# A change to a kernel

A Trainium2 kernel in raw Bass. Each change is traced through the code before it is run; then its result is given, and at the end why.

## The inputs

From the reference program:

~~~python
kernel_name = 'mk_flamingo_gated_d4_seqx_r4_9e7516'
~~~

The reference program's inputs, by name, type and shape:

~~~text
x: float32 [8, 112, 1024]
ctx_4096: float32 [8, 375, 1024]
g_xattn: float32 [4]
g_ffn: float32 [4]
L0_xattn_Wq: float32 [1536, 1024]
L0_xattn_Wk: float32 [384, 1024]
L0_xattn_Wv: float32 [384, 1024]
L0_xattn_Wo: float32 [1024, 1536]
L0_ffn_qweight: int8 [1024, 1024]
L0_ffn_wparams: float32 [1024]
L0_ffn_bias: float32 [1024]
L1_xattn_Wq: float32 [1024, 1024]
L1_xattn_bq: float32 [1024]
L1_xattn_Wk: float32 [1024, 1024]
L1_xattn_bk: float32 [1024]
L1_ffn_Wq: float32 [64, 1024]
L1_ffn_Wr: float32 [48, 64]
L1_ffn_aux_keys: float32 [256, 64]
L1_ffn_aux_values: float32 [256, 1024]
L1_ffn_Wvd: float32 [64, 1024]
L1_ffn_Wvu: float32 [1024, 64]
L1_ffn_Wu1: float32 [256, 1024]
L1_ffn_bu1: float32 [256]
L1_ffn_Wu2: float32 [1, 256]
L1_ffn_bu2: float32 [1]
L1_ffn_gate_w1: float32 []
L1_ffn_gate_bias: float32 []
L1_ffn_log_rel: float32 [256]
L2_xattn_Wq: float32 [1024, 1024]
L2_xattn_Wk: float32 [1024, 256]
L2_xattn_Wv: float32 [1024, 256]
L2_xattn_Wo: float32 [1024, 1024]
L2_ffn_w_gate_up: float32 [8192, 1024]
L2_ffn_w_down: float32 [1024, 4096]
L3_xattn_affine_w: float32 [16]
L3_xattn_affine_b: float32 [1]
L3_ffn_gate_w: float32 [8, 1024]
L3_ffn_lora_A: float32 [8, 64, 1024]
L3_ffn_lora_B: float32 [8, 1024, 64]
~~~

## The kernel

This version passes the check below. Parts that the changes do not touch are left out, as marked.

~~~python
from contextlib import ExitStack
import concourse.bass as bass
from concourse import mybir
F32 = mybir.dt.float32
BF16 = mybir.dt.bfloat16
FP8 = mybir.dt.float8e4
I8 = mybir.dt.int8
U32 = mybir.dt.uint32
ALU = mybir.AluOpType
ACT = mybir.ActivationFunctionType
AX = mybir.AxisListType.X
B, Q, D = 8, 112, 1024
CTX = 375
P = 128
KC = D // P
PAIRS = B // 2
# ... lines 17 to 24 left out
        self.full = [ctx.enter_context(nc.semaphore(f"bank_full{k}")) for k in range(8)]
        self.free = [ctx.enter_context(nc.semaphore(f"bank_free{k}")) for k in range(8)]
        self.used = [0] * 8
class Turns:
    def __init__(self, banks, order, rounds):
        self.banks, self.at, self.per = banks, {}, [0] * 8
        for name, k in order:
            self.at[name] = (k, self.per[k])
            self.per[k] += 1
        self.start = list(banks.used)
        for k in range(8):
            banks.used[k] += rounds * self.per[k]
    def tile(self, name):
        return self.banks.tile[self.at[name][0]]
    def full(self, name):
        return self.banks.full[self.at[name][0]]
    def free(self, name):
        return self.banks.free[self.at[name][0]]
    def count(self, name, turn):
        k, n = self.at[name]
        return turn * self.per[k] + (self.start[k] + n + 1)
class Scope:
# ... lines 47 to 50 left out
    def sb(self, name, shape, dt=F32):
        return self.ctx.enter_context(self.nc.sbuf_tensor(f"{self.stage}_{name}", shape, dt))
# ... lines 53 to 63 left out
        self.identb = s.sb("identb", [P, P], BF16)
# ... lines 65 to 91 left out
def stream_x(sp, x, x_in, x_out, x_loaded, x_done, x_stored):
    for s in range(2):
        sp.dma_start(x[:, s, :], x_in[s]).then_inc(x_loaded[s], 16)
    def store(b, p, s):
        sp.wait_ge(x_done, b + 1)
        sp.dma_start(x_out[b], x[:, s, :]).then_inc(x_stored[s], 16)
        sp.wait_ge(x_stored[s], p * 16 + 16)
# ... lines 99 to 152 left out
class Nearest:
# ... lines 154 to 204 left out
    def store(self, eng, b):
        t0, n = self.tiles[0], len(self.tiles)
        eng.wait_ge(self.rank_ready, b + 1)
        eng.dma_start(self.ranks[b][:, t0:t0 + n, :].rearrange("p t k -> p (t k)"), self.rank[:].rearrange("p t a k -> p (t a k)"))\
           .then_inc(self.rank_stored, 16)
# ... lines 210 to 220 left out
def quantised_ffn(nc, C, banks, gate, x_in, x_out, qweightT, wparams, bias):
    QMAX = 127.0
    with ExitStack() as ctx:
        s_ = Scope(nc, ctx, "qffn")
# ... lines 225 to 239 left out
        x_loaded = [s_.sem(f"x_loaded{i}") for i in range(2)]
        x_stored = [s_.sem(f"x_stored{i}") for i in range(2)]
        z_loaded = [s_.sem(f"z_loaded{i}") for i in range(2)]
        z_ready, q_free, y_free = s_.sem("z_ready"), s_.sem("q_free"), s_.sem("y_free")
        q_ready, qT_ready, y_ready, x_done = s_.sem("q_ready"), s_.sem("qT_ready"), s_.sem("y_ready"), s_.sem("x_done")
        part_done = s_.sem("part_done")
        rows_scaled = s_.sem("rows_scaled")
        turns = Turns(banks, [(("T", s), s) for s in range(2)]
                      + [(("y", s, n), 2 + 2 * s + n) for s in range(2) for n in range(2)], PAIRS)
# ... lines 249 to 329 left out
        def _(pool):
# ... lines 331 to 336 left out
            with pool.Fori(0, PAIRS) as p:
                for s in range(2):
# ... lines 339 to 343 left out
                    pool.tensor_tensor(x[:, s, :], x[:, s, :], y[:, s, :], ALU.add).then_inc(x_done, 1)
                    pool.wait_ge(x_done, p * 2 + (s + 1))
                    pool.sem_inc(y_free, 1)
def turn_rows(pe, C, turns, src, name, s, p, n=2):
# ... lines 348 to 354 left out
def copy_turned(act, turns, dst, name, s, p, ready, n=2):
# ... lines 356 to 361 left out
def project(pe, turns, lhsT, w, name, s, p, n=2):
# ... lines 363 to 369 left out
def plain_attention(nc, C, banks, gate, x_in, x_out, A, nearest):
    SCALE = float(D) ** -0.5
    with ExitStack() as ctx:
        s_ = Scope(nc, ctx, "plain")
# ... lines 374 to 385 left out
        x_loaded = [s_.sem(f"x_loaded{i}") for i in range(2)]
        x_stored = [s_.sem(f"x_stored{i}") for i in range(2)]
        z_loaded = [s_.sem(f"z_loaded{i}") for i in range(2)]
        ctx_loaded = [s_.sem(f"ctx_loaded{i}") for i in range(2)]
        ctx_free = [s_.sem(f"ctx_free{i}") for i in range(2)]
        z_ready, zT_ready, q_ready, qT_ready, t_ready, tT_ready = (
            s_.sem(n) for n in ("z_ready", "zT_ready", "q_ready", "qT_ready", "t_ready", "tT_ready"))
        max_ready, probs_ready, pT_ready, x_done = (
            s_.sem(n) for n in ("max_ready", "probs_ready", "pT_ready", "x_done"))
# ... lines 395 to 398 left out
        turns = Turns(banks, order, PAIRS)
        block = ctx.enter_context(nc.Block())
        @block.sync
        def _(sp):
            for s in range(2):
                sp.dma_start(z[:, s, :], x_in[s]).then_inc(z_loaded[s], 16)
# ... lines 405 to 420 left out
        def _(pe):
            pe.wait_ge(wq_loaded, 16)
            with pe.Fori(0, PAIRS) as p:
# ... lines 424 to 429 left out
                for s in range(2):
                    pe.wait_ge(q_ready, p * 2 + (s + 1))
# ... lines 432 to 497 left out
        def _(dve):
            for s in range(2):
                dve.sem_inc(ctx_free[s], 1)
# ... lines 501 to 503 left out
            def pair(p, last):
                for s in range(2):
                    points.begin(dve, p * 2 + s, s, p)
                for s in range(2):
                    for i in range(2 - s):
                        points.sort(dve, p * 2, 0, 2 * s + i)
                    for h in range(2):
# ... lines 511 to 513 left out
                        dve.tensor_tensor(q[:, s, c], turns.tile(t)[0:Q, :], bq[:, c], ALU.add).then_inc(turns.free(t), 1)
                    dve.drain().then_inc(q_ready, 1)
# ... lines 516 to 523 left out
                for s in range(2):
# ... lines 525 to 531 left out
                    dve.tensor_scalar(nmax[:, s, :], total[:, s, :], qbk[:, s, :], SCALE, ALU.add, ALU.mult).then_inc(max_ready, 1)
# ... lines 533 to 544 left out
                for s in range(2):
                    dve.wait_ge(x_loaded[s], p * 16 + 16)
                    for h in range(2):
# ... lines 548 to 550 left out
                        dve.scalar_tensor_tensor(out=x[:, s, c], in0=turns.tile(t)[0:Q, :], scalar=coef[:, s, :],
                                                 in1=x[:, s, c], op0=ALU.mult, op1=ALU.add).then_inc(turns.free(t), 1)
                    dve.drain().then_inc(x_done, 1)
                    dve.drain().then_inc(ctx_free[s], 1)
            every_pair(dve, pair)
def memory_ffn(nc, C, banks, gate, x_in, x_out, A):
    BOT, RDIM, NSLOT, HU = 64, 48, 256, 256
    TAU_LOW, TAU_HIGH, EARLY_EXIT = 0.5, 2.0, 0.05
    with ExitStack() as ctx:
        s_ = Scope(nc, ctx, "mem")
# ... lines 561 to 581 left out
        x_loaded = [s_.sem(f"x_loaded{i}") for i in range(2)]
        x_stored = [s_.sem(f"x_stored{i}") for i in range(2)]
        z_loaded = [s_.sem(f"z_loaded{i}") for i in range(2)]
# ... lines 585 to 588 left out
        max_ready, w_ready, wT_ready, v_ready, x_done = (
            s_.sem(n) for n in ("max_ready", "w_ready", "wT_ready", "v_ready", "x_done"))
        prep = Turns(banks, [("lsum", 0), ("rk", 1), ("av", 2)], 1)
        turns = Turns(banks, [(("zT", s, h), 2 * s + h) for s in range(2) for h in range(2)]
                      + [("query", 4), ("hid", 5), ("rq", 6), ("learned", 7)]
                      + [(("scores", s), s) for s in range(2)] + [(("wT", s), 2 + s) for s in range(2)] + [("v", 4)]
                      + [(("o", s, h), (5, 6, 7, 0)[2 * s + h]) for s in range(2) for h in range(2)], PAIRS)
# ... lines 596 to 602 left out
        def _(sp):
            with sp.Fori(0, PAIRS) as p:
                for s in range(2):
                    sp.wait_ge(pre_free[s], p + 1)
                    sp.dma_start(x[:, s, :], x_in[p * 2 + s]).then_inc(pre_loaded[s], 16)
            for s in range(2):
                sp.wait_ge(pre_free[s], PAIRS + 1)
            for s in range(2):
                sp.dma_start(z[:, s, :], x_in[s]).then_inc(z_loaded[s], 16)
# ... lines 612 to 729 left out
        def _(dve):
            for s in range(2):
                dve.sem_inc(pre_free[s], 1)
# ... lines 733 to 751 left out
            dve.sem_inc(lsum_ready, 1)
# ... lines 753 to 760 left out
            def pair(p, last):
# ... lines 762 to 764 left out
                for s in range(2):
                    dve.wait_ge(x_loaded[s], p * 16 + 16)
                    dve.scalar_tensor_tensor(out=x[:, s, :], in0=z[:, s, :], scalar=gc, in1=x[:, s, :], op0=ALU.mult, op1=ALU.add)
                dve.drain()
                for s in range(2):
                    t = ("zT", s, 1)
                    dve.wait_ge(turns.full(t), turns.count(t, p))
                    dve.sem_inc(z_free, 1)
# ... lines 773 to 816 left out
                for s in range(2):
                    for h in range(2):
# ... lines 819 to 821 left out
                        dve.scalar_tensor_tensor(out=x[:, s, c], in0=turns.tile(t)[0:Q, :], scalar=coef[:, s:s + 1],
                                                 in1=x[:, s, c], op0=ALU.mult, op1=ALU.add).then_inc(turns.free(t), 1)
                    dve.drain().then_inc(x_done, 1)
            every_pair(dve, pair)
def experts_ffn(nc, C, banks, gate, x_in, x_out, A):
    NE, RANK = 8, 64
    R = NE * RANK
    with ExitStack() as ctx:
        s_ = Scope(nc, ctx, "moe")
# ... lines 831 to 837 left out
        h, hT = s_.sb("h", [Q, 2, R]), s_.sb("hT", [P, 2, R // P, Q])
        norm = Norm(s_, 2)
        w_loaded = s_.sem("w_loaded")
        x_loaded = [s_.sem(f"x_loaded{i}") for i in range(2)]
        x_stored = [s_.sem(f"x_stored{i}") for i in range(2)]
        z_loaded = [s_.sem(f"z_loaded{i}") for i in range(2)]
        z_ready, zT_ready, max_ready, prob_ready, h_ready, hT_ready, x_done, numbered = (
            s_.sem(n) for n in ("z_ready", "zT_ready", "max_ready", "prob_ready", "h_ready", "hT_ready", "x_done", "numbered"))
        turns = Turns(banks, [(("zT", s, i), 4 * s + i) for s in range(2) for i in range(2)]
                      + [((n, s), 4 * s + i) for n, i in (("gate", 2), ("h", 3)) for s in range(2)]
                      + [(("hT", s, 0), 4 * s) for s in range(2)]
                      + [(("o", s, i), 4 * s + 1 + i) for s in range(2) for i in range(2)], PAIRS)
# ... lines 850 to 852 left out
        def _(sp):
            for s in range(2):
                sp.dma_start(z[:, s, :], x_in[s]).then_inc(z_loaded[s], 16)
# ... lines 856 to 903 left out
        def _(dve):
# ... lines 905 to 907 left out
            def pair(p, last):
# ... lines 909 to 943 left out
                for s in range(2):
                    dve.wait_ge(x_loaded[s], p * 16 + 16)
                    for i in range(2):
# ... lines 947 to 949 left out
                        dve.tensor_tensor(x[:, s, c], turns.tile(t)[0:Q, :], x[:, s, c], ALU.add).then_inc(turns.free(t), 1)
                    dve.drain().then_inc(x_done, 1)
            every_pair(dve, pair)
def latent_attention(nc, C, banks, gate, x_in, x_out, A, nearest):
    H, KV, HD = 16, 4, 96
    G = H // KV
    S = CTX + Q
# ... lines 957 to 960 left out
    with ExitStack() as ctx:
        s_ = Scope(nc, ctx, "latent")
# ... lines 963 to 965 left out
        hT = s_.sb("hT", [P, KC, S])
# ... lines 967 to 975 left out
        x_loaded = [s_.sem(f"x_loaded{i}") for i in range(2)]
        x_stored = [s_.sem(f"x_stored{i}") for i in range(2)]
        hT_free, ctx_loaded = s_.sem("hT_free"), s_.sem("ctx_loaded")
        z_ready, zT_ready, v_ready, kT_ready, q_ready, qT_ready = (
            s_.sem(n) for n in ("z_ready", "zT_ready", "v_ready", "kT_ready", "q_ready", "qT_ready"))
        max_ready, probs_ready, pT_ready, heads_done, o_ready, oT_ready, y_ready, x_done = (
            s_.sem(n) for n in ("max_ready", "probs_ready", "pT_ready", "heads_done", "o_ready", "oT_ready", "y_ready", "x_done"))
# ... lines 983 to 993 left out
        turns = Turns(banks, order, B)
        block = ctx.enter_context(nc.Block())
        @block.sync
        def _(sp):
            def load_x(b, s):
                sp.dma_start(x[:, s, :], x_in[b]).then_inc(x_loaded[s], 16)
            def load_rest(b):
                sp.wait_ge(hT_free, b + 1)
                sp.dma_start(hT[:, :, 0:CTX], A["ctxT"][b].rearrange("(k p) n -> p k n", p=P)).then_inc(ctx_loaded, 16)
                points.load(sp, b, 0)
            with sp.Fori(0, PAIRS) as p:
                for s in range(2):
                    sp.wait_ge(x_stored[s], p * 16 + 16)
                    load_x(p * 2 + s, s)
                    load_rest(p * 2 + s)
            for s in range(2):
                sp.wait_ge(x_stored[s], 16 * PAIRS + 16)
            points.stored(sp)
        @block.gpsimd
        def _(pool):
            for s in range(2):
                pool.sem_inc(x_stored[s], 16)
# ... lines 1016 to 1019 left out
            with pool.Fori(0, PAIRS) as p:
                for s in range(2):
                    pool.wait_ge(y_ready, p * 2 + (s + 1))
                    pool.tensor_tensor(x[:, s, :], x[:, s, :], y[:], ALU.add).then_inc(x_done, 1)
        @block.tensor
        def _(pe):
# ... lines 1026 to 1031 left out
            def sequence(b):
# ... lines 1033 to 1045 left out
                for i in range(4):
                    t = ("qT", i)
                    pe.wait_ge(q_ready, b * 3 + min(3, (i * 4 * HD + 4 * HD - 1) // 512 + 1))
# ... lines 1049 to 1096 left out
        def _(act):
            with act.Fori(0, PAIRS) as p:
                for s in range(2):
# ... lines 1100 to 1115 left out
                    for i in range(3):
                        empty(("q", i), q[:, i * 512:(i + 1) * 512], turns.tile(("q", i))[0:Q, :], scale=SCALE)
                        act.drain().then_inc(q_ready, 1)
                    act.sem_inc(hT_free, 1)
# ... lines 1120 to 1140 left out
                    act.wait_ge(x_done, b + 1)
                    act.dma_start(x_out[b], x[:, s, :]).then_inc(x_stored[s], 16)
        @block.vector
        def _(dve):
            dve.sem_inc(hT_free, 1)
            points.credits(dve)
            with dve.Fori(0, PAIRS) as p:
                for s in range(2):
                    b = p * 2 + s
                    dve.wait_ge(x_loaded[s], p * 16 + 16)
# ... lines 1151 to 1187 left out
def grouped_attention(nc, C, banks, gate, x_in, x_out, A, wall, scales, codes):
# ... lines 1189 to 1191 left out
    with ExitStack() as ctx:
        s_ = Scope(nc, ctx, "grouped")
# ... lines 1194 to 1210 left out
        x_loaded = [s_.sem(f"x_loaded{i}") for i in range(2)]
        x_stored = [s_.sem(f"x_stored{i}") for i in range(2)]
        ctx_loaded = [s_.sem(f"ctx_loaded{i}") for i in range(2)]
        ctx_free = [s_.sem(f"ctx_free{i}") for i in range(2)]
        z_ready, zT_ready, v_ready, q_ready, qT_ready = (
            s_.sem(n) for n in ("z_ready", "zT_ready", "v_ready", "q_ready", "qT_ready"))
        last_ready = s_.sem("last_ready")
        passed = s_.sem("passed")
        max_ready, exp_ready, sum_ready, probs_ready, pT_ready, heads_done, oT_ready, x_done = (
            s_.sem(n) for n in ("max_ready", "exp_ready", "sum_ready", "probs_ready", "pT_ready", "heads_done", "oT_ready", "x_done"))
# ... lines 1221 to 1233 left out
        turns = Turns(banks, order, B)
# ... lines 1235 to 1245 left out
        def _(sp):
# ... lines 1247 to 1249 left out
            for s in range(2):
                sp.dma_start(x[:, s, :], x_in[s]).then_inc(x_loaded[s], 16)
# ... lines 1252 to 1254 left out
            def sequence(p, s, last):
                for n in range(3):
                    slot, turn, u = unit(p, s, n)
                    sp.wait_ge(code_ready, p * 6 + (3 * s + n + 1))
                    sp.dma_start(codes[u], code[:, slot, :].bitcast(U32)).then_inc(code_stored[slot], 16)
                    sp.dma_start(scales[u], scale[:, slot, :]).then_inc(code_stored[slot], 16)
                more = not isinstance(p, int)
                if more:
                    sp.wait_ge(ctx_free[s], p + 1)
                    sp.dma_start(cT[:, s], A["ctxT"][p * 2 + (s + 2)].rearrange("(k p) n -> p k n", p=P)).then_inc(ctx_loaded[s], 16)
                sp.wait_ge(x_done, p * 2 + (s + 1))
                sp.dma_start(x_out[p * 2 + s], x[:, s, :]).then_inc(x_stored[s], 16)
                sp.wait_ge(x_stored[s], p * 16 + 16)
                if more:
                    sp.dma_start(x[:, s, :], x_in[p * 2 + (s + 2)]).then_inc(x_loaded[s], 16)
            every(sp, sequence)
            for i in range(2):
                sp.wait_ge(code_stored[i], 32 * 3 * PAIRS + 32)
        @block.tensor
        def _(pe):
# ... lines 1275 to 1280 left out
            def turned(p, s, n, first, last):
                for i in range(first, last):
                    t = ("w", n, i)
                    pe.wait_ge(rounded_ready, (p * 6 + (3 * s + n)) * 4 + (i + 1))
                    pe.wait_ge(turns.free(t), turns.count(t, p * 2 + s))
                    o = turns.tile(t)[:].bitcast(BF16)
                    for k in range(KC):
                        mm = pe.transpose(o[:, k * P:(k + 1) * P], rounded[:, i % 2, k * P:(k + 1) * P], C.identb[:])
                    mm.then_inc(turns.full(t), 1)
            with pe.Fori(0, PAIRS) as p:
                for s in range(2):
# ... lines 1292 to 1308 left out
                    pe.wait_ge(q_ready, b + 1)
# ... lines 1310 to 1313 left out
                    for step in range(QUADS + 3):
                        m = step
                        if m < QUADS:
                            for j in range(4):
                                t = ("S", m, j)
                                r = slice(j * HD, (j + 1) * HD)
# ... lines 1320 to 1352 left out
        def _(act):
            for i in range(2):
                act.sem_inc(code_stored[i], 32)
            norm.root(act, 0, 0)
            def sequence(p, s, last):
                b = p * 2 + s
                def coded(n, first, last):
                    slot, turn, _ = unit(p, s, n)
                    if first == 0:
                        act.wait_ge(code_stored[slot], turn * 32 + 32)
                    for i in range(first, last):
                        t = ("w", n, i)
                        act.wait_ge(turns.full(t), turns.count(t, b))
                        act.sem_inc(passed, 1)
                        o = code[:, slot, :].rearrange("p (k i c) -> p k i c", i=4, c=P)[:, :, i, :] if n < 2 else \
                            code[:, slot, i * D:(i + 1) * D].rearrange("p (k c) -> p k c", c=P)
                        act.copy(o, turns.tile(t)[:].bitcast(BF16).rearrange("p (k c) -> p k c", c=P), saturate=False)\
# ... lines 1370 to 1382 left out
                for i in range(2):
                    empty(("q", 0, i), q[:, i * 512:(i + 1) * 512], turns.tile(("q", 0, i))[0:Q, :], scale=SCALE)
                    if i == 1:
                        act.drain().then_inc(q_ready, 1)
# ... lines 1387 to 1392 left out
                act.sem_inc(ctx_free[s], 1)
# ... lines 1394 to 1427 left out
            every(act, sequence)
        @block.gpsimd
        def _(pool):
            for i in range(2):
                pool.dma_start(raw[:, i], wall[i]).then_inc(raw_loaded[i], 16)
            def sequence(p, s, last):
                b = p * 2 + s
                for n in range(3):
                    after = 3 * s + n + 2
                    if isinstance(p, int) and after >= 6:
                        continue
                    slot, _, u = unit(p + after // 6, after // 3 % 2, after % 3)
                    pool.wait_ge(raw_free, p * 6 + (3 * s + n + 1))
                    pool.dma_start(raw[:, slot], wall[u]).then_inc(raw_loaded[slot], 16)
                for m in range(QUADS):
                    pool.wait_ge(sum_ready, b * QUADS + (m + 1))
                    pool.sem_inc(passed, 1)
                    for j in range(4):
                        pool.tensor_scalar(pr[:, m % 3, j, :], pr[:, m % 3, j, :], rsum[:, m, j:j + 1], 1.0, ALU.mult, ALU.mult)\
                            .then_inc(probs_ready, 1)
            every(pool, sequence)
        @block.vector
        def _(dve):
            def rounding(p, s, n):
                slot, turn, _ = unit(p, s, n)
                m = 4 if n < 2 else 1
                sc, rs = scale[:, slot, 0:m], rscale[:, slot, 0:m]
                dve.wait_ge(raw_loaded[slot], turn * 16 + 16)
                dve.wait_ge(code_stored[slot], turn * 32 + 32)
                dve.tensor_reduce(sc, raw[:, slot, :].rearrange("p (r w) -> p r w", r=m), AX, ALU.max, apply_absolute_value=True)
# ... lines 1458 to 1463 left out
                for i in range(4):
                    v = raw[:, slot, i * D:(i + 1) * D]
                    dve.tensor_scalar(v, v, rscale[:, slot, i % m:i % m + 1], MAGIC, ALU.mult, ALU.add)
                dve.drain()
                for i in range(4):
# ... lines 1469 to 1471 left out
                    op = dve.tensor_scalar(rounded[:, i % 2, :], raw[:, slot, i * D:(i + 1) * D], MAGIC, 7.0, ALU.subtract, ALU.min)
                    op.then_inc(rounded_ready, 1)
                dve.drain().then_inc(raw_free, 1)
            def normalised(p, s, b):
                dve.wait_ge(x_loaded[s], p * 16 + 16)
# ... lines 1477 to 1481 left out
            def sequence(p, s, last):
                b = p * 2 + s
                for n in range(3):
                    rounding(p, s, n)
                for step in range(QUADS + 2):
                    m = step
                    if m < QUADS:
                        for j in range(4):
                            t = ("S", m, j)
                            dve.wait_ge(turns.full(t), turns.count(t, b))
                            dve.tensor_reduce(nmax[:, m, j:j + 1], turns.tile(t)[0:Q, 0:CTX], AX, ALU.max, negate=True)\
                               .then_inc(max_ready, 1)
                        dve.wait_ge(exp_ready, b * QUADS + (m + 1))
                        dve.reciprocal(rsum[:, m, :], rsum[:, m, :]).then_inc(sum_ready, 1)
                    m = step - 2
                    if m >= 0:
                        if m >= 2:
                            if m == 5:
                                dve.wait_ge(turns.full(("o", 0)), turns.count(("o", 0), b))
                            else:
                                dve.wait_ge(heads_done, b * 6 + (m - 1 - (m > 5)))
                        for k in range(2):
                            t = ("pT", m, k)
                            dve.wait_ge(turns.full(t), turns.count(t, b))
                            dve.tensor_copy(pT[:, m % 2, k, :, :], turns.tile(t)[0:CT, 0:4 * Q].rearrange("p (j q) -> p j q", j=4))\
                               .then_inc(turns.free(t), 1)
                        dve.drain().then_inc(pT_ready, 1)
                if not last:
                    normalised(p + s, 1 - s, b + 1)
                for i in range(2):
                    t = ("y", 0, i)
                    c = slice(i * 512, (i + 1) * 512)
                    dve.wait_ge(turns.full(t), turns.count(t, b))
                    dve.scalar_tensor_tensor(out=x[:, s, c], in0=turns.tile(t)[0:Q, :], scalar=C.gates[0:Q, gate:gate + 1],
                                             in1=x[:, s, c], op0=ALU.mult, op1=ALU.add).then_inc(turns.free(t), 1)
                dve.drain().then_inc(x_done, 1)
            every(dve, sequence)
def hadamard_ffn(nc, C, banks, gate, x_in, x_out, A, scales, codes):
    F, NF, STEPS = 4096, 32, 8
    G = NF // STEPS
    SPLIT = 80
    with ExitStack() as ctx:
        s_ = Scope(nc, ctx, "ffn")
        wgu, wd = s_.sb("wgu", [P, 16, F], FP8), s_.sb("wd", [P, 8, F], FP8)
        sgu, sd = s_.sb("sgu", [P, 16, 4]), s_.sb("sd", [P, 8, 4])
        had = s_.sb("had", [P, P])
        sdb = s_.sb("sdb", [Q, D])
        x, z = s_.sb("x", [Q, 2, D]), s_.sb("z", [Q, D])
        ha, hb = s_.sb("ha", [Q, F]), s_.sb("hb", [Q, F])
        q, hq = s_.sb("q", [Q, D], BF16), s_.sb("hq", [Q, F], BF16)
        qT, hqT = s_.sb("qT", [P, KC, Q], BF16), s_.sb("hqT", [P, NF, Q], BF16)
# ... lines 1533 to 1539 stand in the diff
        x_loaded = [s_.sem(f"x_loaded{i}") for i in range(2)]
        x_stored = [s_.sem(f"x_stored{i}") for i in range(2)]
        q_ready, qT_ready, gs_ready, sl_ready, us_ready, h_ready = (
            s_.sem(n) for n in ("q_ready", "qT_ready", "gs_ready", "sl_ready", "us_ready", "h_ready"))
        ha_ready, ha_free, sum_ready, diff_ready, hq_ready, hqT_ready, x_done = (
            s_.sem(n) for n in ("ha_ready", "ha_free", "sum_ready", "diff_ready", "hq_ready", "hqT_ready", "x_done"))
        prep = Turns(banks, [(("sd", i), 6 + i) for i in range(2)], 1)
        order = [("xT", 0), ("sx", 1)]
# ... lines 1548 to 1562 stand in the diff
            sp.dma_start(sgu[:], scales[0:16].rearrange("u p r -> p u r")).then_inc(gu_loaded, 16)
            for i in range(4):
                sp.dma_start(wgu[:, 4 * i:4 * i + 4, :].bitcast(U32), codes[4 * i:4 * i + 4].rearrange("u p w -> p u w"))\
                  .then_inc(gu_loaded, 16)
            sp.dma_start(had[:], A["hadamard"]).then_inc(wd_loaded, 16)
            sp.dma_start(sd[:], scales[16:24].rearrange("u p r -> p u r")).then_inc(wd_loaded, 16)
            sp.dma_start(wd[:].bitcast(U32), codes[16:24].rearrange("u p w -> p u w")).then_inc(wd_loaded, 16)
            for s in range(2):
# ... lines 1571 to 1586 stand in the diff
                t = "xT"
                pe.wait_ge(q_ready, b + 1)
                pe.wait_ge(ahead.free(t), ahead.count(t, b))
                o = ahead.tile(t)[:].bitcast(BF16)
                for k in range(KC):
                    mm = pe.transpose(o[:, k * Q:(k + 1) * Q], q[:, k * P:(k + 1) * P], C.identb[0:Q, 0:Q])
                mm.then_inc(ahead.full(t), 1)
                t = "sx"
                pe.wait_ge(ahead.free(t), ahead.count(t, b))
                pe.matmul(ahead.tile(t)[:, 0:Q], sx[:].broadcast_to([Q, P]), C.ident[0:Q, 0:Q], start=True, stop=True)\
                  .then_inc(ahead.full(t), 1)
                pe.wait_ge(qT_ready, b + 1)
                for j in range(STEPS):
                    for name, u0 in (("g", 0), ("u", 8)):
                        t = (name, j)
                        pe.wait_ge(ahead.free(t), ahead.count(t, b))
                        pe.sem_inc(passed, 1)
                        for i in range(G):
                            f = G * j + i
                            for k in range(KC):
                                c = (k * 4 + f % 4) * P
                                mm = pe.matmul(ahead.tile(t)[:, i * Q:(i + 1) * Q], wgu[:, u0 + f // 4, c:c + P], qT[:, k, :],
                                               start=(k == 0), stop=(k == KC - 1))
                        mm.then_inc(ahead.full(t), 1)
            pe.wait_ge(gu_loaded, 16 * 5)
            gate_and_up(0)
            pe.wait_ge(wd_loaded, 16 * 3)
            for i in range(2):
                t = ("sd", i)
                pe.wait_ge(prep.free(t), prep.count(t, 0))
                for u in range(4):
# ... lines 1618 to 1625 stand in the diff
                    pe.wait_ge(turns.free(t), turns.count(t, b))
# ... lines 1627 to 1652 stand in the diff
                act.wait_ge(ahead.full("xT"), ahead.count("xT", b))
                act.copy(qT[:], ahead.tile("xT")[:].bitcast(BF16)[:, 0:KC * Q].rearrange("p (k q) -> p k q", k=KC))\
                   .then_inc(ahead.free("xT"), 1)
                act.wait_ge(ahead.full("sx"), ahead.count("sx", b))
                if not isinstance(b, int) or b > 0:
                    act.wait_ge(us_ready, b * STEPS)
                act.activation(sxb[:], ahead.tile("sx")[:, 0:Q], ACT.Copy).then_inc(ahead.free("sx"), 1)
                act.drain().then_inc(qT_ready, 1)
                for j in range(STEPS):
                    if j == STEPS - 1 and quantise:
                        norm.root(act, 0, b + 1)
                    act.wait_ge(gs_ready, b * STEPS + (j + 1))
                    if j >= 2 or not isinstance(b, int) or b > 0:
                        act.wait_ge(h_ready, b * STEPS + (j - 1))
                    for i in range(G):
                        f = G * j + i
                        act.activation(sl[:, j % 2, i, :], gs[:, j % 2, i, :], ACT.Silu, scale=sgu[:, f // 4, f % 4:f % 4 + 1])
                    act.drain().then_inc(sl_ready, 1)
            norm.root(act, 0, 0)
            gate_and_up(0, True)
            for i in range(2):
                t = ("sd", i)
                act.wait_ge(prep.full(t), prep.count(t, 0))
# ... lines 1676 to 1698 stand in the diff
        def sides(k):
            return (ha, hb) if k % 2 == 0 else (hb, ha)
        @block.gpsimd
        def _(pool):
            def product(b, j):
                pool.wait_ge(sl_ready, b * STEPS + (j + 1))
                pool.wait_ge(us_ready, b * STEPS + (j + 1))
# ... lines 1706 to 1713 stand in the diff
                    pool.wait_ge(sum_ready, b * 5 + (k + 1))
                    for l in range(1 << k):
                        op = pool.tensor_tensor(d[:, :, l, 0:SPLIT], a[:, :, l, 0:SPLIT], c[:, :, l, 0:SPLIT], ALU.subtract)
                    op.then_inc(diff_ready, 1)
                    if gate_up:
                        product(b + 1, k)
                if gate_up:
                    for j in range(5, STEPS):
                        product(b + 1, j)
            rounds(pool, sequence)
        @block.vector
        def _(dve):
            def reduced(src, scale, rscale, unit):
                dve.tensor_reduce(scale, src, AX, ALU.max, apply_absolute_value=True)
                dve.drain()
                divide(dve, scale, rscale, 7.0)
                dve.tensor_scalar(scale, scale, unit, 1e-8, ALU.mult, ALU.max)
                dve.drain()
                dve.reciprocal(rscale, scale)
                dve.drain()
                if unit != 1.0:
                    dve.tensor_scalar(rscale, rscale, unit, None, ALU.mult)
                    dve.drain()
            def integers(dst, src, rscale):
                dve.tensor_scalar(src, src, rscale, MAGIC, ALU.mult, ALU.add)
                dve.drain()
                return dve.tensor_scalar(dst, src, MAGIC, 7.0, ALU.subtract, ALU.min)
            def statistics(b):
                dve.wait_ge(z_loaded, b * 16 + 16)
                norm.statistics(dve, z[:], 0)
            def quantised(b):
                norm.scale(dve, z[:], z[:], 0, b)
                dve.drain()
                if not isinstance(b, int) or b > 0:
                    dve.wait_ge(ahead.full("sx"), ahead.count("sx", b - 1))
                reduced(z[:], sx[:], rsx[:], 1.0)
                integers(q[:], z[:], rsx[:]).then_inc(q_ready, 1)
# ... lines 1751 to 1768 left out
            def butterfly(b, k):
# ... lines 1770 to 1772 left out
                dve.tensor_tensor(sc[:, :, 0], sa[:, :, 0], sb[:, :, 1], ALU.add)
                for l in range(1 << k):
                    dve.tensor_tensor(d[:, :, l, SPLIT:P], a[:, :, l, SPLIT:P], c[:, :, l, SPLIT:P], ALU.subtract)
            dve.sem_inc(ha_free, 1)
            statistics(0)
            quantised(0)
            dve.wait_ge(gu_loaded, 16 * 5)
            for j in range(STEPS):
                if j == STEPS - 1:
                    statistics(1)
# ... lines 1783 to 1790 stand in the diff
                    butterfly(b, k)
                    if gate_up:
                        step(b + 1, k)
                    dve.drain()
                    dve.wait_ge(diff_ready, b * 5 + (k + 1))
# ... lines 1796 to 1804 stand in the diff
                if quantise:
                    statistics(b + 2)
                if gate_up:
# ... lines 1808 to 1824 stand in the diff
    with ExitStack() as ctx:
        s_ = Scope(nc, ctx, "points")
        x, z = s_.sb("x", [Q, 2, D]), s_.sb("z", [Q, 2, D])
        norm = Norm(s_, 2)
        wcol, sel, wsel = s_.sb("wcol", [Q, 1]), s_.sb("sel", [Q, R]), s_.sb("wsel", [Q, R])
        bias, count, eights = s_.sb("bias", [P, 1]), s_.sb("count", [P, 1]), s_.sb("eights", [P, KC])
# ... lines 1831 to 1843 left out
        passed = s_.sem("passed")
        x_loaded = [s_.sem(f"x_loaded{i}") for i in range(2)]
        x_stored = [s_.sem(f"x_stored{i}") for i in range(2)]
# ... lines 1847 to 1849 left out
        spread_ready, onehot_ready, val_ready, flat_ready, x_done = (
            s_.sem(n) for n in ("spread_ready", "onehot_ready", "val_ready", "flat_ready", "x_done"))
        steps = [("spread", 0), ("spread", 1), ("table", 0)]
        for u in range(U + 2):
# ... lines 1854 to 1859 left out
            if u >= 2 and (u - 2) % 4 == 3:
                steps.append(("turn", (u - 2) // 4))
# ... lines 1862 to 1865 left out
        for name, i in steps:
            if name == "spread":
                order += [((name, i, h), 2 * (i % 2) + h) for h in range(2)]
            elif name == "look":
                order.append(((name, i), 4 + i % 2))
            elif name == "back":
# ... lines 1872 to 1874 left out
        turns = Turns(banks, order, PAIRS)
        block = ctx.enter_context(nc.Block())
        @block.sync
        def _(sp):
# ... lines 1879 to 1883 left out
            for s in range(2):
                sp.dma_start(x[:, s, :], x_in[s]).then_inc(x_loaded[s], 16)
            def sequence(p, s):
                b = p * 2 + s
                sp.wait_ge(flat_ready, b + 1)
                sp.dma_start(flat_dram[s], flat[:, s].rearrange("a n k -> a (n k)")).then_inc(flat_stored, 16)
                sp.wait_ge(flat_stored, b * 16 + 16)
                sp.dma_start(back[:, s].rearrange("p t f -> p (t f)"),
                             flat_dram[s].rearrange("a c -> (a c)").rearrange("(p c) -> p c", p=P)).then_inc(back_loaded, 16)
                sp.wait_ge(x_done, b + 1)
                sp.dma_start(x_out[b], x[:, s, :]).then_inc(x_stored[s], 16)
                sp.wait_ge(x_stored[s], p * 16 + 16)
            with sp.Fori(0, PAIRS - 1) as p:
                for s in range(2):
                    sequence(p, s)
                    sp.dma_start(x[:, s, :], x_in[p * 2 + (s + 2)]).then_inc(x_loaded[s], 16)
            for s in range(2):
                sequence(PAIRS - 1, s)
        @block.gpsimd
        def _(pool):
            with pool.Fori(0, PAIRS) as p:
# ... lines 1905 to 1908 left out
        def _(pe):
            pe.wait_ge(wsel_ready, 1)
            with pe.Fori(0, PAIRS) as p:
                for name, i in steps:
                    if name == "spread":
# ... lines 1914 to 1916 left out
                        for h in range(2):
                            t = (name, i, h)
                            pe.wait_ge(turns.free(t), turns.count(t, p))
                            for j in range(4):
                                mm = pe.matmul(turns.tile(t)[:, j * P:(j + 1) * P], lob[:, s, 4 * h + j, k:k + 1].broadcast_to([P, P]),
                                               C.identb[:], start=True, stop=True)
                            mm.then_inc(turns.full(t), 1)
                    elif name == "table":
# ... lines 1925 to 1930 left out
                    elif name == "look":
# ... lines 1932 to 1941 left out
                    elif name == "turn":
# ... lines 1943 to 1945 left out
                        pe.sem_inc(passed, 1)
# ... lines 1947 to 1959 left out
        def _(act):
            with act.Fori(0, PAIRS) as p:
                norm.root(act, 0, p * 2)
                for name, i in steps:
# ... lines 1964 to 1973 left out
                    elif name == "turn":
# ... lines 1975 to 1981 left out
        def _(dve):
            dve.sem_inc(idx_used, 2)
            dve.wait_ge(consts_loaded, 80)
            dve.tensor_scalar(wsel[:], sel[:], wcol[:], None, ALU.mult).then_inc(wsel_ready, 1)
            def indices(p, s):
# ... lines 1987 to 1991 left out
                dve.tensor_scalar(hi[:, s], hi[:, s], MAGIC, MAGIC, ALU.add, ALU.subtract)
                dve.drain()
                dve.scalar_tensor_tensor(out=lob[:, s], in0=hi[:, s], scalar=-float(P), in1=point[:, s], op0=ALU.mult, op1=ALU.add)\
# ... lines 1995 to 2000 left out
            def split(p, s):
                t = ("table", s)
                dve.wait_ge(turns.full(t), turns.count(t, p))
                dve.tensor_scalar(table[:, s], turns.tile(t)[:, 0:AR], bias[:], None, ALU.add).then_inc(turns.free(t), 1)
# ... lines 2005 to 2013 left out
            def keep(p, i):
# ... lines 2015 to 2019 left out
                dve.tensor_reduce(val[:, k].rearrange("p r t -> p t r"), kept[:, i % 2].rearrange("p t a r -> p t r a"), AX, ALU.add)\
                   .then_inc(val_ready, 1)
            def update(p, s):
                for h in range(2):
# ... lines 2024 to 2026 left out
                    op = dve.scalar_tensor_tensor(out=xs, in0=turns.tile(t)[0:Q, :].rearrange("f (j q) -> f j q", j=4),
                                                  scalar=C.gates[0:Q, gate:gate + 1], in1=xs, op0=ALU.mult, op1=ALU.add)
                    op.then_inc(turns.free(t), 1)
                dve.drain().then_inc(x_done, 1)
            with dve.Fori(0, PAIRS) as p:
                indices(p, 0)
                dve.wait_ge(x_loaded[0], p * 16 + 16)
# ... lines 2034 to 2037 left out
                for i in range(U + 1):
                    if i == 4:
                        dve.wait_ge(x_loaded[1], p * 16 + 16)
# ... lines 2041 to 2093 left out
def program(nc, A, x_in, x_out, only=None):
    with ExitStack() as ctx:
        banks = Banks(nc, ctx)
        C = Consts(nc, ctx)
# ... lines 2098 to 2134 left out
~~~

## The check

Each version is built for the chip and then run in the instruction-level simulator with its race detector on. The run must end, and the outputs must be finite and agree with the reference within bounds. A version can fail by a data race, a semaphore race, a deadlock, NaN or inf, wrong values, a read of memory that it has not written, or a refusal by the build. The simulator fills memory that was never written with NaN and refuses most reads of bytes that still belong to an earlier tile.

## Change 1, to the kernel above

~~~diff
--- before.py
+++ after.py
@@ -1533,7 +1533,7 @@
         h = s_.sb("h", [P, NF, Q])
         gs, sl, us = (s_.sb(n, [P, 2, G, Q]) for n in ("gs", "sl", "us"))
         sxb = s_.sb("sxb", [P, Q])
-        sx, rsx, sh, rsh = (s_.sb(n, [Q, 1]) for n in ("sx", "rsx", "sh", "rsh"))
+        sx, rsx, rsh, sh = (*(s_.sb(n, [Q, 1]) for n in ("sx", "rsx", "rsh")), s_.sb("sh", [Q, 2]))
         norm = Norm(s_, 1)
         gu_loaded, wd_loaded, sdb_ready, z_loaded = (s_.sem(n) for n in ("gu_loaded", "wd_loaded", "sdb_ready", "z_loaded"))
         passed = s_.sem("passed")
@@ -1548,15 +1548,16 @@
         for j in range(STEPS):
             order += [(("g", j), 2 * (j % 2)), (("u", j), 2 * (j % 2) + 1)]
         ahead = Turns(banks, order, B)
-        turns = Turns(banks, [(("h", i), 4 + i % 4) for i in range(8)] + [(("hT", i), 4 + i) for i in range(4)]
-                      + [(("y", i), 4 + i) for i in range(2)], B)
+        turns = Turns(banks, [(("h", i), 4 + i % 2) for i in range(8)], B)
+        behind = Turns(banks, [(("hT", i), 6 + i % 2) for i in range(4)] + [(("y", i), 6 + i) for i in range(2)], B)
         block = ctx.enter_context(nc.Block())
         def rounds(eng, sequence):
-            with eng.Fori(0, PAIRS - 1) as p:
-                for s in range(2):
-                    sequence(p, s, True, True)
-            sequence(PAIRS - 1, 0, True, False)
-            sequence(PAIRS - 1, 1, False, False)
+            sequence(0, 0, 0, True, True, True)
+            with eng.Fori(0, PAIRS - 2) as p:
+                for s in range(2):
+                    sequence(p * 2 + (1 + s), 1 - s, p + s, False, True, True)
+            for b in range(B - 3, B):
+                sequence(b, b % 2, b // 2, False, b + 1 < B, b + 2 < B)
         @block.sync
         def _(sp):
             sp.dma_start(z[:], x_in[0]).then_inc(z_loaded, 16)
@@ -1571,16 +1572,20 @@
                 sp.dma_start(x[:, s, :], x_in[s]).then_inc(x_loaded[s], 16)
             sp.wait_ge(q_ready, 1)
             sp.dma_start(z[:], x_in[1]).then_inc(z_loaded, 16)
-            def sequence(p, s, gate_up, quantise):
+            def store(b, slot, turn):
+                sp.wait_ge(x_done, b + 1)
+                sp.dma_start(x_out[b], x[:, slot, :]).then_inc(x_stored[slot], 16)
+                sp.wait_ge(x_stored[slot], turn * 16 + 16)
+            def sequence(b, slot, turn, first, gate_up, quantise):
                 if quantise:
-                    sp.wait_ge(q_ready, p * 2 + (s + 2))
-                    sp.dma_start(z[:], x_in[p * 2 + (s + 2)]).then_inc(z_loaded, 16)
-                sp.wait_ge(x_done, p * 2 + (s + 1))
-                sp.dma_start(x_out[p * 2 + s], x[:, s, :]).then_inc(x_stored[s], 16)
-                sp.wait_ge(x_stored[s], p * 16 + 16)
-                if quantise:
-                    sp.dma_start(x[:, s, :], x_in[p * 2 + (s + 2)]).then_inc(x_loaded[s], 16)
+                    sp.wait_ge(q_ready, b + 2)
+                    sp.dma_start(z[:], x_in[b + 2]).then_inc(z_loaded, 16)
+                if not first:
+                    store(b - 1, 1 - slot, turn + (slot - 1))
+                    if gate_up:
+                        sp.dma_start(x[:, 1 - slot, :], x_in[b + 1]).then_inc(x_loaded[1 - slot], 16)
             rounds(sp, sequence)
+            store(B - 1, 1, PAIRS - 1)
         @block.tensor
         def _(pe):
             def gate_and_up(b):
@@ -1618,8 +1623,26 @@
                     mm = pe.matmul(prep.tile(t)[0:Q, u * P:(u + 1) * P], sd[:, 4 * i + u, 0:1].broadcast_to([P, Q]), C.ident[:],
                                    start=True, stop=True)
                 mm.then_inc(prep.full(t), 1)
-            def sequence(p, s, gate_up, quantise):
-                b = p * 2 + s
+            def turned(b):
+                pe.wait_ge(hq_ready, b + 1)
+                for i in range(4):
+                    t = ("hT", i)
+                    pe.wait_ge(behind.free(t), behind.count(t, b))
+                    o = behind.tile(t)[:].bitcast(BF16)
+                    for c in range(8):
+                        mm = pe.transpose(o[:, c * Q:(c + 1) * Q], hq[:, (8 * i + c) * P:(8 * i + c + 1) * P], C.identb[0:Q, 0:Q])
+                    mm.then_inc(behind.full(t), 1)
+            def down(b):
+                pe.wait_ge(hqT_ready, b + 1)
+                for i in range(2):
+                    t = ("y", i)
+                    pe.wait_ge(behind.free(t), behind.count(t, b))
+                    pe.sem_inc(passed, 1)
+                    for c in range(NF):
+                        mm = pe.matmul(behind.tile(t)[0:Q, :], hqT[:, c, :], wd[:, 4 * i:4 * i + 4, c * P:(c + 1) * P],
+                                       start=(c == 0), stop=(c == NF - 1))
+                    mm.then_inc(behind.full(t), 1)
+            def sequence(b, slot, turn, first, gate_up, quantise):
                 for i in range(8):
                     t = ("h", i)
                     pe.wait_ge(h_ready, b * STEPS + (i + 1))
@@ -1627,26 +1650,15 @@
                     for c in range(4):
                         mm = pe.matmul(turns.tile(t)[0:Q, c * P:(c + 1) * P], h[:, 4 * i + c, :], had[:], start=True, stop=True)
                     mm.then_inc(turns.full(t), 1)
+                if not first:
+                    turned(b - 1)
                 if gate_up:
                     gate_and_up(b + 1)
-                pe.wait_ge(hq_ready, b + 1)
-                for i in range(4):
-                    t = ("hT", i)
-                    pe.wait_ge(turns.free(t), turns.count(t, b))
-                    o = turns.tile(t)[:].bitcast(BF16)
-                    for c in range(8):
-                        mm = pe.transpose(o[:, c * Q:(c + 1) * Q], hq[:, (8 * i + c) * P:(8 * i + c + 1) * P], C.identb[0:Q, 0:Q])
-                    mm.then_inc(turns.full(t), 1)
-                pe.wait_ge(hqT_ready, b + 1)
-                for i in range(2):
-                    t = ("y", i)
-                    pe.wait_ge(turns.free(t), turns.count(t, b))
-                    pe.sem_inc(passed, 1)
-                    for c in range(NF):
-                        mm = pe.matmul(turns.tile(t)[0:Q, :], hqT[:, c, :], wd[:, 4 * i:4 * i + 4, c * P:(c + 1) * P],
-                                       start=(c == 0), stop=(c == NF - 1))
-                    mm.then_inc(turns.full(t), 1)
+                if not first:
+                    down(b - 1)
             rounds(pe, sequence)
+            turned(B - 1)
+            down(B - 1)
         @block.scalar
         def _(act):
             def gate_and_up(b, quantise):
@@ -1676,23 +1688,26 @@
                 act.activation(sdb[:, i * 512:(i + 1) * 512], prep.tile(t)[0:Q, :], ACT.Copy,
                                scale=C.gates[0:Q, gate:gate + 1]).then_inc(prep.free(t), 1)
             act.drain().then_inc(sdb_ready, 1)
-            def sequence(p, s, gate_up, quantise):
-                b = p * 2 + s
+            def turned(b):
+                for i in range(4):
+                    t = ("hT", i)
+                    act.wait_ge(behind.full(t), behind.count(t, b))
+                    act.copy(hqT[:, 8 * i:8 * i + 8, :], behind.tile(t)[:].bitcast(BF16)[:, 0:8 * Q].rearrange("p (c q) -> p c q", c=8))\
+                       .then_inc(behind.free(t), 1)
+                act.drain().then_inc(hqT_ready, 1)
+            def sequence(b, slot, turn, first, gate_up, quantise):
                 act.wait_ge(ha_free, b + 1)
                 for i in range(8):
                     t = ("h", i)
                     act.wait_ge(turns.full(t), turns.count(t, b))
                     act.activation(ha[:, i * 512:(i + 1) * 512], turns.tile(t)[0:Q, :], ACT.Copy).then_inc(turns.free(t), 1)
                 act.drain().then_inc(ha_ready, 1)
+                if not first:
+                    turned(b - 1)
                 if gate_up:
                     gate_and_up(b + 1, quantise)
-                for i in range(4):
-                    t = ("hT", i)
-                    act.wait_ge(turns.full(t), turns.count(t, b))
-                    act.copy(hqT[:, 8 * i:8 * i + 8, :], turns.tile(t)[:].bitcast(BF16)[:, 0:8 * Q].rearrange("p (c q) -> p c q", c=8))\
-                       .then_inc(turns.free(t), 1)
-                act.drain().then_inc(hqT_ready, 1)
             rounds(act, sequence)
+            turned(B - 1)
         def half(v, k):
             w = v.rearrange("q (m two l c) -> q m two l c", two=2, l=1 << k, c=P)
             return w[:, :, 0], w[:, :, 1]
@@ -1706,8 +1721,7 @@
                 pool.tensor_tensor(h[:, G * j:G * j + G, :], sl[:, j % 2], us[:, j % 2], ALU.mult).then_inc(h_ready, 1)
             for j in range(STEPS):
                 product(0, j)
-            def sequence(p, s, gate_up, quantise):
-                b = p * 2 + s
+            def sequence(b, slot, turn, first, gate_up, quantise):
                 for k in range(5):
                     src, dst = sides(k)
                     (a, c), (_, d) = half(src[:], k), half(dst[:], k)
@@ -1783,8 +1797,18 @@
                 step(0, j)
             quantised(1)
             dve.wait_ge(sdb_ready, 1)
-            def sequence(p, s, gate_up, quantise):
-                b = p * 2 + s
+            def finished(b, slot, turn):
+                dve.wait_ge(x_loaded[slot], turn * 16 + 16)
+                for i in range(2):
+                    t = ("y", i)
+                    c = slice(i * 512, (i + 1) * 512)
+                    dve.wait_ge(behind.full(t), behind.count(t, b))
+                    dve.scalar_tensor_tensor(out=hb[:, c], in0=behind.tile(t)[0:Q, :], scalar=sh[:, slot:slot + 1], in1=sdb[:, c],
+                                             op0=ALU.mult, op1=ALU.mult).then_inc(behind.free(t), 1)
+                dve.drain()
+                dve.tensor_tensor(x[:, slot, :], x[:, slot, :], hb[:, 0:D], ALU.add).then_inc(x_done, 1)
+                dve.drain()
+            def sequence(b, slot, turn, first, gate_up, quantise):
                 dve.wait_ge(ha_ready, b + 1)
                 dve.sem_inc(sum_ready, 1)
                 for k in range(5):
@@ -1796,9 +1820,12 @@
                     if k < 4:
                         dve.sem_inc(sum_ready, 1)
                 dve.sem_inc(ha_free, 1)
-                reduced(hb[:], sh[:], rsh[:], 2.0 ** -6)
+                reduced(hb[:], sh[:, slot:slot + 1], rsh[:], 2.0 ** -6)
                 if gate_up:
                     step(b + 1, 5)
+                if not first:
+                    t = ("hT", 3)
+                    dve.wait_ge(behind.full(t), behind.count(t, b - 1))
                 integers(hq[:], hb[:], rsh[:]).then_inc(hq_ready, 1)
                 if gate_up:
                     step(b + 1, 6)
@@ -1808,17 +1835,10 @@
                     step(b + 1, 7)
                 if quantise:
                     quantised(b + 2)
-                dve.wait_ge(x_loaded[s], p * 16 + 16)
-                for i in range(2):
-                    t = ("y", i)
-                    c = slice(i * 512, (i + 1) * 512)
-                    dve.wait_ge(turns.full(t), turns.count(t, b))
-                    dve.scalar_tensor_tensor(out=hb[:, c], in0=turns.tile(t)[0:Q, :], scalar=sh[:], in1=sdb[:, c],
-                                             op0=ALU.mult, op1=ALU.mult).then_inc(turns.free(t), 1)
-                dve.drain()
-                dve.tensor_tensor(x[:, s, :], x[:, s, :], hb[:, 0:D], ALU.add).then_inc(x_done, 1)
-                dve.drain()
+                if not first:
+                    finished(b - 1, 1 - slot, turn + (slot - 1))
             rounds(dve, sequence)
+            finished(B - 1, 1, PAIRS - 1)
 def gather_points(nc, C, banks, gate, x_in, x_out, A, nearest):
     K, R, AR = 16, Q // 16, KC * Q // 16
     U = 2 * K
~~~

### Trace

1. The diff, in order.
 - Allocations: `sh` becomes `[Q, 2]`; `sx`, `rsx`, `rsh` stay `[Q, 1]`.
 - `turns` keeps only `h`, on banks 4 and 5. The new `behind` holds `hT` on banks 6/7 and `y` on 6/7.
 - `rounds` passes `(b, slot, turn, first, gate_up, quantise)`: b=0 peeled, a loop of PAIRS-2, then b=5..7.
 - Sync: the store of b-1 and the load of `x_in[b+1]` sit in round b, with a tail store.
 - Tensor: `turned(b-1)` goes before `gate_and_up(b+1)`, `down(b-1)` after it, and a tail is added.
 - Scalar: `turned(b-1)` follows `ha_ready`.
 - Gpsimd: only the signature changes.
 - Vector: `finished(b-1)` ends round b, a wait on `("hT", 3)` is added before `integers(hq...)`, and `sh` is indexed by slot.

2. Indices. The loop has p=0,1. With s=0: b=1,3, slot 1, turn p = 0,1. With s=1: b=2,4, slot 0, turn p+1 = 1,2. All match b%2 and b//2. The tail b=5 has gate_up and quantise, b=6 gate_up only, b=7 neither. The previous round is `1 - slot, turn + (slot - 1)`: b=2 gives slot 1, turn 0; b=3 gives slot 0, turn 1. Both are right.

3. Bank counts. In `behind`, bank 6 takes hT0, hT2, y0 and bank 7 takes hT1, hT3, y1, so per=3. `turns` has per=4 on banks 4 and 5. `prep` used banks 6/7 once, and `behind.start` includes that turn. Does the Tensor queue fill in that order? It runs `turned(b-1)` then `down(b-1)` each round, and the tail supplies b=7: 8 rounds, as `Turns(..., B)` books. Every fill waits on `behind.free`, and each read increments it: scalar for hT, vector for y. One tile per bank is outstanding at a time, so no wait can be met by a foreign increment.

4. Is there a cycle? In round b the Tensor queue does h (needs `h_ready` from products of round b-1, and scalar copies), then `turned(b-1)`, which needs `hq_ready` b from round b-1, scalar frees and, for hT0 and hT1 from b=2 on, vector's frees of y of b-2 (`finished(b-2)`, in round b-1). Scalar copies the eight h tiles first, then hT0..3, then does gate/up work: the same order as Tensor. With two h banks, h2 waits for the copy of h0, which needs only `ha_free`, incremented in round b-1. Vector then runs `step(b+1, 0..7)` against `gate_and_up(b+1)`, `quantised(b+2)` against `sx` of b+1, and only then `finished(b-1)`, which needs `down(b-1)`. Tensor reaches that after gate/up, whose vector consumers are all already past. The hT3 wait sits after step 5, and Tensor fills hT3 before gate/up begins. No cycle.

5. Round 0: Tensor does h and `gate_and_up(1)`, scalar the same. Vector writes `hq` with no hT wait, as nothing has read it. Round 7: Tensor does h, `turned(6)`, `down(6)`, then tail `turned(7)` on `hq_ready` 8 and `down(7)` on `hqT_ready` 8. Scalar's `turned(B - 1)` and vector's `finished(B - 1, 1, PAIRS - 1)` match.

6. Sync queue. Round b waits `q_ready` b+2 (reached by `quantised(b+1)` in round b-1) and loads z before blocking on `x_done` b. Could `statistics(b+2)` starve? Sync's earlier block is `x_done` b-1, incremented at the end of vector round b-1. No. `x_in[b+1]` is loaded for b=1..6, so blocks 2..7, after the store of b-1 from that slot completes. For x_in[2], `x_loaded[0]` reaches 32, and `finished(2, 0, 1)` waits 32. For x_in[7], slot 1 reaches 64 = 3*16+16.

7. Was a wait lost on `hq`? Formerly the y wait ordered round b+1's write of `hq` after the transposes. Now `dve.wait_ge(behind.full(t), behind.count(t, b - 1))` for hT3 does. The Trainium skill on TensorE says matmuls complete in program order, so hT3 covers hT0..2 as well. Closed.

8. `hqT` overwrite. Scalar writes it for b-1 after hT full of b-1. Those transposes follow `down(b-2)` on the Tensor queue, which was the reader, and completion is in program order.

9. `sh` and `rsh`. Round b writes `sh[:, slot]`; `finished(b)` reads it in round b+1 while that round writes the other column. The next write to the column is in round b+2, after the drain ending `finished`. `rsh` is consumed within its own round. A `[Q, 1]` slice of `sh` is a legal scalar, written before its first read in round 1.

10. `hb` as scratch. `finished(b-1)` overwrites `hb[:, 0:1024]` in round b. Is round b's hidden vector still needed? It was turned into `hq` by `integers` earlier on the same queue, so its value is spent. Gpsimd reads and writes of `hb` in round b are covered by the `diff_ready` wait of k=4. Gpsimd's first write in round b+1 waits `sum_ready`, incremented after the closing `dve.drain()` of `finished`.

11. The tight spot is b=7. With no step and no `quantised`, the second op of `integers` reads `hb` and the first `scalar_tensor_tensor` of `finished` writes it, with no drain between. The waits between them, `x_loaded` and y full of round 6, do not depend on that read. It is a write after a read on one vector queue. The Trainium skill calls this queue strict FIFO and says the next op does not start until the pipe empties, though its § on two unwaited instructions lets one that is not held start earlier; the staleness it measures is read-after-write. The later write follows the earlier elements' reads in stream order: the `integers` op reads columns from 0 upward and the writer covers 0..511 only after starting behind it. The first op's in-place write of `hb` is drained before the second op, so no write-after-write is open. This leaves a residual doubt, not a found fault.

12. `finished` itself: two writes to disjoint halves of `hb`, a drain, then the add into x with `x_done`. It reads one PSUM operand plus `sdb`, as before. `sdb_ready` was awaited before the rounds.

13. `h` reuse: products for b+1 come after `sum_ready` of round b, which follows `ha_ready`, hence all h matmuls. That order is intact. Space grows by about 4 bytes on roughly 195 KB of about 208 KiB. The middles of `step` and `norm` are left out; their call order is unchanged.

14. Weighing. Counts, slots, order and buffer lifetimes all close. The riskiest new access is the write of `hb` by `finished(b-1)` inside round b. Against gpsimd it is closed by the `diff_ready` wait and the final `dve.drain()`; at b=7, against vector's own read, it is closed only by queue order. The new overwrite of `hq` is closed by the hT3 wait. The forecast is that the version passes, with a small chance of a reported race at that `hb` write.

Verdict before the run: it passes the check (chance of passing: 85 in 100).

### Result

The version failed with a data race.

~~~text
RaceCondition: Single-core race (core 0)
WRITE(ffn_hb) without proper synchronization with prior op READ(ffn_hb) which is DVE instruction #3089, but this WRITE is only synchronized with DVE instructions through #3088.
Prior Instruction I-15425 : DVE TensorScalarPtr out=[dt.bfloat16@ffn_hq_set:[[4096, 112], [1, 4096]]] in=[dt.float32@ffn_hb_set:[[4096, 112], [1, 4096]], 12582912, 7] op0=AluOpType.subtract reverse0=False op1=AluOpType.min reverse1=False apply_transpose=False is_tensor_scalar_addr=False is_scalar_tensor_tensor=False is_tensor_tensor_scan=False negate_second_output=False  update:S[ffn_hq_ready]++1
Current Instruction I-15428 : DVE TensorScalarPtr wait:S[bank_full6]>=202 out=[dt.float32@ffn_hb_set:[[4096, 112], [1, 512]]] in=[dt.float32@bank6_set:[[512, 112], [1, 512]], dt.float32@ffn_sh_set:[[2, 112], [1, 1]], dt.float32@ffn_sdb_set:[[1024, 112], [1, 512]]] op0=AluOpType.mult reverse0=False op1=AluOpType.mult reverse1=False apply_transpose=False is_tensor_scalar_addr=False is_scalar_tensor_tensor=True is_tensor_tensor_scan=False negate_second_output=False  update:S[bank_free6]++1
~~~

## Trying a fix

Step 11 of the trace found this at b=7. I-15425 (DVE #3089) is the second op of `integers`, reading `ffn_hb`; I-15428 is the first write of `finished(6, ...)`, synchronized only through #3088. Queue order does not suffice: a `dve.drain()` must precede `finished`.

~~~diff
--- before.py
+++ after.py
@@ -1837,4 +1837,5 @@
                     quantised(b + 2)
                 if not first:
+                    dve.drain()
                     finished(b - 1, 1 - slot, turn + (slot - 1))
             rounds(dve, sequence)
~~~

The drain completes the read of `hb` by `integers` before either half is overwritten, in every round that calls `finished`. It waits on no semaphore and moves no count or space, so it can add no deadlock. The remaining risk is a second fault after this late point, in `turned(7)`, `down(7)` or the last store. Their counts and buffer lifetimes recount cleanly, so a pass is very likely. Chance of passing: 93 in 100.

The patched version passed the check.

The patched version passed, so the new `dve.drain()` closes the reported pair and no second fault shows; it was not run on a chip. It cures the fault and keeps the change's schedule, but it also drains in rounds 1 to 6, where no race was reported. In rounds 1 to 5 the drains in `quantised(b + 2)` already order the read before `finished`. In round 6 only `step` stands between, and its lines are left out, so whether the drain is needed there cannot be read from the printed code. "must precede" is too strong: `dve.wait_ge(hq_ready, b + 1)` before `finished` would likewise order the read. No other printed place needs the mend.

## Why change 1 failed

The rule, from the message, is that a Vector write needs a drain or a semaphore path covering an earlier Vector read of the same bytes. Before the change the y wait of the same b gave that path: `hq_ready` from the read, the transposes, `hqT_ready`, `down`. The y of b-1 does not depend on the read.

Harm on a chip is unclear. By the Trainium skill's VectorE model the write is likely not held, so it may start early, but the staleness measured there is read-after-write.

The trace in hindsight. Step 11 reached the exact pair, then closed it: "The later write follows the earlier elements' reads in stream order". That assumed FIFO issue orders memory accesses, although the same step cited that an instruction that is not held starts earlier. Its "columns from 0 upward" was also unchecked. The operation is a single-source one between SBUF tensors, and the Trainium skill's 2-port mode, if engaged, reads two halves at once.

Step 7 listed the removed y wait as protection for `hq` only and did not ask the same for `hb`. Step 10's "its value is spent" again rests on queue order; the patched version puts a drain behind it.

Step 14 ranked the right access as riskiest but forecast a pass.

To carry over. When a consumer is moved from this round's result to the previous round's, list every buffer its old semaphore wait protected, scratch included. In the last round, where the optional work drops out, look for a drain or semaphore between a Vector read and the next Vector write of the same bytes.
